# A change to a kernel

A Trainium2 kernel in raw Bass. Each change is traced through the code before it is run; then its result is given, and at the end why.

## The inputs

From the reference program:

~~~python
kernel_name = 'mk_seq_preln_d2_jaxref_r8_9b059a'
~~~

The reference program's inputs, by name, type and shape:

~~~text
L0_attn_x: bfloat16 [1, 2048, 256]
L0_attn_W_qkv: bfloat16 [256, 768]
L0_attn_b_qkv: bfloat16 [768]
L0_attn_W_out: bfloat16 [256, 256]
L0_attn_b_out: bfloat16 [256]
L0_ffn_router_w: float32 [2048, 256]
L0_ffn_router_b: float32 [2048]
L0_ffn_expert_w: float32 [8, 256, 256]
L0_ffn_expert_b: float32 [8, 256]
L1_attn_d_kv_w: float32 [64, 256]
L1_attn_d_kv_b: float32 [64]
L1_attn_u_k_w: float32 [2048, 64]
L1_attn_u_k_b: float32 [2048]
L1_attn_u_v_w: float32 [2048, 64]
L1_attn_u_v_b: float32 [2048]
L1_attn_d_q_w: float32 [64, 256]
L1_attn_d_q_b: float32 [64]
L1_attn_u_q_w: float32 [2048, 64]
L1_attn_u_q_b: float32 [2048]
L1_attn_qr_w: float32 [1024, 64]
L1_attn_qr_b: float32 [1024]
L1_attn_out_w: float32 [256, 2048]
L1_attn_out_b: float32 [256]
L1_ffn_SU_ug: float32 [256]
L1_ffn_SU_dp: float32 [1024]
L1_ffn_Wscale_ug: float32 [2048]
L1_ffn_Wscale_dp: float32 [256]
L1_ffn_W_up: float32 [1024, 256]
L1_ffn_W_gate: float32 [1024, 256]
L1_ffn_W_down: float32 [256, 1024]
~~~

## The kernel

This version passes the check below. Parts that the changes do not touch are left out, as marked.

~~~python
from contextlib import ExitStack
import concourse.bass as bass
import numpy as np
from concourse import mybir
F32 = mybir.dt.float32
BF16 = mybir.dt.bfloat16
F16 = mybir.dt.float16
F32R = mybir.dt.float32r
ACT = mybir.ActivationFunctionType
ALU = mybir.AluOpType
AX_X = mybir.AxisListType.X
P = 128
BANK = 512
EPS = 1e-5
MASKED = -1e30
class Chain:
    def __init__(self, sem):
        self.sem, self.n = sem, 0
    def next(self):
        self.n += 1
        return self.n
# ... lines 22 to 28 left out
def decoder_two_layers(nc, x_in, wq0, bq0, wk0, bk0, wv, bv, wout, bout, rwT, ewT, eb3, c_pick,
                       dlatT, blat, uq, uk, bq, uv, buv, qr1T, qr2T, br1, br2, outwT, outb,
                       su_ug, su_dp, ws_ug, ws_dp, wupT, wgateT, wdownT,
                       c_ident, c_mask, c_blocks, c_had, c_trig, out):
    T, D = x_in.shape[1], x_in.shape[2]
    NT, KD, NB = T // P, D // P, T // BANK
    NH, HD = 16, 16
    E, O = 8, D
    EO = E * O
    C, DH = 64, 128
    INTER = wupT.shape[1]
# ... lines 40 to 47 stand in the diff
        single = [ctx.enter_context(nc.psum_tensor(f"{n}{use}", [P, w * BANK], F32))
                  for n, w in (("psS", 4), ("psT", 1), ("psU", 1), ("psO", 1), ("psP", 1))]
        return single[0], single[1:3], single[3], single[4], [t[:, :].bitcast(BF16) for t in single[1:3]]
    eight = ExitStack()
    psS, psT, psO, psP, psTb = eight_banks(eight, 0)
    dve_step = Chain(sem("dve_step"))
    pool_step = Chain(sem("pool_step"))
    ident = sb(top, "ident", [P, P])
    identb = sb(top, "identb", [P, P], BF16)
    x2 = sb(top, "x2", [P, NT, D])
    rden = sb(top, "rden", [P, 2])
    def norm_tiles(ctx, tag):
        return (sb(ctx, f"stats{tag}", [P, NT, 6]), sb(ctx, f"mv{tag}", [P, NT, 2]), sb(ctx, f"rstd{tag}", [P, NT]))
    def norm_vector(tiles, x, h, var_ready, root_ready, rows_ready):
        stats, mv, rstd = tiles
        for t in range(NT):
            ins = dve.bn_stats(stats[:, t, :], x[:, t, :])
        ins.then_inc(dve_step.sem, 1)
        dve.wait_ge(dve_step.sem, dve_step.next())
        for t in range(NT):
            ins = dve.bn_aggr(mv[:, t, :], stats[:, t, :])
        ins.then_inc(dve_step.sem, 1)
        dve.wait_ge(dve_step.sem, dve_step.next())
        dve.tensor_scalar(rstd[:, :], mv[:, :, 1], EPS, None, ALU.add).then_inc(var_ready, 1)
        dve.wait_ge(root_ready, 1)
        dve.reciprocal(rstd[:, :], rstd[:, :]).then_inc(dve_step.sem, 1)
        dve.wait_ge(dve_step.sem, dve_step.next())
        for t in range(NT):
            dve.tensor_scalar(h[:, t, :], x[:, t, :], mv[:, t, 0:1], rstd[:, t:t + 1],
                              ALU.subtract, ALU.mult).then_inc(rows_ready, 1)
    def norm_scalar(tiles, var_ready, root_ready):
        rstd = tiles[2]
        act.wait_ge(var_ready, 1)
        act.activation(rstd[:, :], rstd[:, :], ACT.Sqrt).then_inc(root_ready, 1)
# ... lines 82 to 84 left out
    def turn_tensor(h, idn, dt, rows_ready, turned, by_vector, by_scalar):
        per = 4 if dt == F32 else 8
        groups = turn_jobs(per)
        for g, group in enumerate(groups):
            bank = psT[g % 2][:, :] if dt == F32 else psTb[g % 2]
            if g >= 2:
                pe.wait_ge((by_vector, by_scalar)[g % 2], g // 2)
            for n, (t, k) in enumerate(group):
                pe.wait_ge(rows_ready, t + 1)
                ins = pe.transpose(bank[:, n * P:(n + 1) * P], h[:, t, k * P:(k + 1) * P], idn)
            ins.then_inc(turned, 1)
        pe.wait_ge(by_vector, len(groups) // 2)
        pe.wait_ge(by_scalar, len(groups) // 2)
    def turn_vector(hT, dt, turned, by_vector):
        per = 4 if dt == F32 else 8
        for g, group in enumerate(turn_jobs(per)):
            bank = psT[g % 2][:, :] if dt == F32 else psTb[g % 2]
            t, k = group[0]
            if g % 2 == 0:
                dve.wait_ge(turned, g + 1)
                dve.tensor_copy(hT[:, k, t * P:(t + per) * P], bank[:, 0:per * P]).then_inc(by_vector, 1)
    def turn_scalar(hT, dt, turned, by_scalar):
        per = 4 if dt == F32 else 8
        for g, group in enumerate(turn_jobs(per)):
            bank = psT[g % 2][:, :] if dt == F32 else psTb[g % 2]
            t, k = group[0]
            if g % 2 == 1:
                act.wait_ge(turned, g + 1)
                act.copy(hT[:, k, t * P:(t + per) * P], bank[:, 0:per * P]).then_inc(by_scalar, 1)
    first_layer = ExitStack()
# ... lines 115 to 119 left out
    def first_attention():
        L = ExitStack()
        norm = norm_tiles(L, 0)
# ... lines 123 to 128 left out
        bq_b, bk_b = (sb(L, f"{n}_b", [P, PAIRS + 1], BF16) for n in ("bq", "bk"))
        bq_f, bk_f = (sb(L, f"{n}_f", [P, PAIRS + 1]) for n in ("bq", "bk"))
# ... lines 131 to 145 left out
        N = ExitStack()
# ... lines 147 to 157 left out
        var_ready, root_ready, rows_ready = sem("a_var"), sem("a_root"), sem("a_rows")
        turned, by_vector, by_scalar = sem("a_turned"), sem("a_byv"), sem("a_bys")
# ... lines 160 to 457 left out
        def gpsimd():
            pool.wait_ge(v_taken, NT)
            for (kind, *at), n in walked(order):
# ... lines 461 to 474 left out
                elif kind == "round":
                    part, = at
                    if part == 2:
                        continue
                    rows = slice(0, 96) if part == 0 else slice(64, 96)
# ... lines 480 to 492 left out
                elif kind == "shift":
# ... lines 494 to 496 left out
                    for h, rows in enumerate((slice(32, 64), slice(96, P))):
                        pool.tensor_tensor(qB[rows, h, c * BANK:(c + 1) * BANK].rearrange("p (r q) -> p r q", r=4),
                                           nmT[rows, c % 2:c % 2 + 1, :].broadcast_to([32, 4, P]), blocks[rows, :, :],
                                           ALU.mult).then_inc(shifted, 1)
                        pool.wait_ge(shifted, 2 * n["shift"] + h + 1)
        def sync():
            sp.dma_start(ident[:, :], c_ident).then_inc(loaded, 16)
            sp.dma_start(x1[:, :, :], x_in[0].rearrange("(t p) d -> p t d", p=P)).then_inc(loaded, 16)
            sp.dma_start(maskf[:, :], c_mask).then_inc(loaded, 16)
            sp.dma_start(rf[:, :, :], rwT.rearrange("(k p) n -> p k n", p=P)).then_inc(loaded_moe, 16)
            sp.dma_start(ef[:, :, :], ewT.rearrange("(k p) n -> p k n", p=P)).then_inc(loaded_moe, 16)
            sp.dma_start(bf[:, :], eb3).then_inc(loaded_moe, 16)
            sp.dma_start(pick[:, :, :], c_pick).then_inc(loaded_moe, 16)
# ... lines 510 to 512 left out
        tensor()
        gpsimd()
# ... lines 515 to 520 stand in the diff
        hB = sb(L, "hB", [P, NT, D], BF16)
        hBT = sb(L, "hBT", [P, KD, T], BF16)
# ... lines 523 to 532 left out
        var_ready, root_ready, rows_ready = sem("m_var"), sem("m_root"), sem("m_rows")
        turned, by_vector, by_scalar = sem("m_turned"), sem("m_byv"), sem("m_bys")
# ... lines 535 to 544 left out
        def tensor():
            turn_tensor(hB, identb[:, :], BF16, rows_ready, turned, by_vector, by_scalar)
            def logits(t):
                if t:
                    pe.wait_ge(logit_taken, 4 * t)
                for j in range(4):
                    cols = slice(j * BANK, (j + 1) * BANK)
# ... lines 552 to 625 left out
        def scalar():
# ... lines 627 to 647 left out
            def scale_experts(t):
# ... lines 649 to 651 left out
                for e in range(E // 2, E):
                    bank = (psO, psP)[e // 2 - 2]
                    act.wait_ge(expert_ready, 4 * t + e // 2 + 1)
                    act.activation(scaled[:, e - E // 2, :], bank[:, (e % 2) * O:(e % 2 + 1) * O], ACT.Copy,
                                   scale=csum[:, t % 2, e:e + 1]).then_inc(scaled_ready, 1)
# ... lines 657 to 666 left out
        def gpsimd():
            def over(t):
# ... lines 669 to 673 left out
                for m in range(2):
                    if t or m:
                        pool.wait_ge(above, 2 * t + m)
                    pool.tensor_tensor(sel[:, b, :, m, :], Lg[:, b, :, :],
                                       two[:, b, m:m + 1, :].broadcast_to([P, E, O]), ALU.subtract).then_inc(above, 1)
            def add_scaled(t):
                pool.wait_ge(mixed, t + 1)
                pool.wait_ge(above, 2 * min(t + 2, NT))
                for e in range(E // 2):
# ... lines 683 to 685 left out
                    pool.tensor_tensor(x2[:, t, :], x2[:, t, :], scaled[:, e, :], ALU.add).then_inc(added, 1)
# ... lines 687 to 692 left out
        scalar()
        tensor()
# ... lines 695 to 902 stand in the diff
        prob = sb(L, "prob", [P, 2, HB])
        parts = sb(L, "parts", [P, RING, 2, HB], F16)
        partsT = sb(L, "partsT", [P, RING, 2, HB // P, P], F16)
        beta_h = sb(L, "beta_h", [P, 1])
        both_sums = sb(L, "both_sums", [P, 2, 2, C])
        ctxp = sb(L, "ctxp", [P, NT, 2, 2 * C], F16)
        ctxT = sb(L, "ctxT", [P, 2, 2 * BATCH, P], F16)
        part = sb(L, "part", [P, D])
# ... lines 911 to 918 left out
        landed = [sem(f"b_landed{s}") for s in range(RING)]
# ... lines 920 to 943 left out
        def tensor():
# ... lines 945 to 961 left out
            def scores(n, g):
# ... lines 963 to 973 left out
                for m in range(2):
                    bank = psS[:, (2 * n + g) % 3, m * BANK:(m + 1) * BANK]
# ... lines 976 to 980 left out
            def context(n, g):
# ... lines 982 to 987 left out
                if g == 0 and outputs(n + 2 - LATER):
                    pe.wait_ge(out_taken, outputs(n + 2 - LATER))
# ... lines 990 to 995 left out
            def output(n):
                if not has_output(n):
                    return
                b, place = batch(n), n % BATCH
                pe.wait_ge(ctx_landed[b % 2], 16 * (b // 2 + 1))
                if n + LATER - 2 >= TILES:
                    pe.wait_ge(ctx_taken, TILES)
                if outputs(n):
# ... lines 1004 to 1010 stand in the diff
            for piece in range(12):
                project(0, piece)
            scores(0, 0)
            scores(0, 1)
            for n in range(TILES + LATER):
# ... lines 1016 to 1018 left out
                context(n - 2, 1)
                output(n - LATER)
# ... lines 1021 to 1032 stand in the diff
                cols = slice(j * BANK, (j + 1) * BANK)
                dve.wait_ge(piece_ready, 12 * head + piece + 1)
                if 4 * head + j:
                    dve.wait_ge(added_up, 4 * head + j)
                dve.scalar_tensor_tensor(out=rot[kind][:, :], in0=psP[:, :], scalar=br[kind][:, head:head + 1],
                                         in1=trig[:, kind, cols], op0=ALU.add, op1=ALU.mult).then_inc(rotated, 1)
            def rest(head, piece):
                slot = q_slot(head, piece // 3)
                dve.wait_ge(folded, 4 * head + piece // 3 + 1)
                dve.scalar_tensor_tensor(out=q_lo[latent, slot, :], in0=psP[latent, :], scalar=beta_h[latent, 0:1],
                                         in1=q_hi[latent, slot, :].bitcast(F32), op0=ALU.add,
                                         op1=ALU.subtract).then_inc(rested, 1)
# ... lines 1045 to 1153 left out
        def gpsimd():
# ... lines 1155 to 1182 left out
            def rest_keys(head, j):
                pool.wait_ge(round_done, 4 * head + j + 1)
                pool.tensor_tensor(k_lo[head % 2][rotary, j * BANK:(j + 1) * BANK], whole[latent, :],
                                   rounded[latent, :].bitcast(F32), ALU.subtract).then_inc(rests_done, 1)
                pool.wait_ge(rests_done, 8 * head + 2 * j + 2)
            def split(n):
                if not 0 <= n < TILES:
                    return
                head, i = divmod(n, NT)
                mean = both_sums[:, n % 2, 0, :]
                mine = slice(head % 2 * C, (head % 2 + 1) * C)
                pool.wait_ge(ctx_taken, n + 1)
                if head >= 2:
                    b = batch(n) - NT // BATCH
                    pool.wait_ge(ctx_landed[b % 2], 16 * (b // 2 + 1))
                pool.tensor_tensor(mean, mean, both_sums[:, n % 2, 1, :], ALU.add).then_inc(ctx_split, 1)
                pool.wait_ge(ctx_split, 3 * n + 1)
                pool.tensor_copy(ctxp[:, i, 0, mine], mean).then_inc(ctx_split, 1)
# ... lines 1201 to 1206 stand in the diff
                pool.wait_ge(out_taken, outputs(n) + 1)
                pool.tensor_tensor(x2[:, n % NT, :], x2[:, n % NT, :], part[:, :], ALU.add).then_inc(out_added, 1)
# ... lines 1209 to 1211 left out
            for j in range(NB):
# ... lines 1213 to 1216 left out
            for n in range(TILES + LATER + 1):
                head, i = n // NT + 1, n % NT
                j, turn = divmod(i - 2, 3)
# ... lines 1220 to 1225 stand in the diff
                if n < TILES:
                    pool.wait_ge(low_done, 2 * n + 1)
                if ahead and 2 <= i <= 13 and turn == 0:
                    add_up(head, j)
                if ahead and 2 <= i <= 13 and turn == 1:
                    rest_queries(head, j, 2 * (n + 1))
                if ahead and 2 <= i <= 13 and turn == 2:
                    rest_keys(head, j)
                split(n - 3)
        def sync():
            def turn_probabilities(n, g):
                s = half_at(n, g)
                sp.wait_ge(low_done, 2 * n + g + 1)
                if turns(n, g) > 1:
                    sp.wait_ge(pv_done, 2 * n + g + 1 - RING)
# ... lines 1241 to 1249 left out
            def turn_contexts(n):
# ... lines 1251 to 1256 left out
                sp.dma_start_transpose(ctxT[:, b % 2, :, :],
                                       ctxp[:, i:i + BATCH, :, :].rearrange("p t a c -> p (t a c)")).then_inc(ctx_landed[b % 2], 16)
# ... lines 1259 to 1273 left out
        nc.all_engine_barrier()
        banks.close()
# ... lines 1276 to 1281 stand in the diff
        hD = sb(L, "hD", [P, NT, D])
        hDT = [sb(L, f"hDT{q}", [P, KD, T], F32R) for q in range(2)]
# ... lines 1284 to 1296 left out
        var_ready, root_ready, rows_ready = sem("f_var"), sem("f_root"), sem("f_rows")
        scales_ready = sem("f_scales")
        up_ready, up_high, up_low = sem("f_up_ready"), sem("f_up_high"), sem("f_up_low")
        butterflied, turned, h_high, h_low = sem("f_butterfly"), sem("f_turned"), sem("f_h_high"), sem("f_h_low")
# ... lines 1301 to 1308 left out
        def sync():
            sp.dma_start(had[:, :, :], c_had.rearrange("s p n -> p s n")).then_inc(loaded, 16)
            for u, w in enumerate((wupT, wgateT)):
                sp.dma_start(wug[:, u, :, :], w.rearrange("(k p) n -> p k n", p=P)).then_inc(loaded, 16)
            sp.dma_start(wdn[:, :, :], wdownT.rearrange("(k p) n -> p k n", p=P)).then_inc(loaded, 16)
            sp.dma_start(su1[:, :], su_ug).then_inc(loaded, 16)
            sp.dma_start(su2[:, :], su_dp).then_inc(loaded, 16)
            sp.dma_start(wsc[:, :, :], ws_ug).then_inc(loaded, 16)
            sp.dma_start(wsd[:, :], ws_dp.partition_broadcast(P)).then_inc(loaded, 16)
            for t in range(NT):
                sp.wait_ge(out_added, t + 1)
                sp.dma_start(out[0, t * P:(t + 1) * P, :], ot[:, t % 2, :]).then_inc(stored[t % 2], 16)
            sp.wait_ge(stored[0], 16 * (NT // 2))
            sp.wait_ge(stored[1], 16 * (NT // 2))
# ... lines 1323 to 1414 left out
        def scalar():
# ... lines 1416 to 1430 left out
            for c in range(NB):
                for m in range(NI):
# ... lines 1433 to 1436 left out
                    act.activation(sg[:, b, :], psS[:, (2 * b + 1) * BANK:(2 * b + 2) * BANK], ACT.Silu,
                                   scale=wsc[:, 1, m:m + 1]).then_inc(silu_done, 1)
        def gpsimd():
            pool.wait_ge(loaded, LOADS)
            src, dst, done = wdn, wdnH, 0
            for h in halvings:
                a, o = (w[:, :, :].rearrange("p (b two h) n -> p b two (h n)", two=2, h=h) for w in (src, dst))
                for side, op in enumerate((ALU.add, ALU.subtract)):
                    if done:
                        pool.wait_ge(butterflied, done)
                    pool.tensor_tensor(o[:, :, side, :], a[:, :, 0, :], a[:, :, 1, :], op).then_inc(butterflied, 1)
                    done += 1
                src, dst = dst, src
        sync()
        vector()
        scalar()
# ... lines 1453 to 1462 stand in the diff
def kernel(**inputs):
    import numpy as np
# ... lines 1465 to 1467 left out
    T, D = a["L0_attn_x"].shape[1:]
    NH, HD, C, DH, E = 16, 16, 64, 128, 8
# ... lines 1470 to 1473 left out
    for name, w, b1 in (("q", W[:, 0:D], b[0:D]), ("k", W[:, D:2 * D], b[D:2 * D])):
        cols = np.zeros((D, NH // 2, 2, 64), w.dtype)
        cols[..., 0:HD] = w.reshape(D, NH // 2, 2, HD)
        rows = np.zeros((NH // 2, 2, 64), w.dtype)
# ... lines 1478 to 1486 left out
    both = np.zeros((3, 32, E * D), np.float32)
# ... lines 1488 to 1535 left out
~~~

## The check

Each version is built for the chip and then run in the instruction-level simulator with its race detector on. The run must end, and the outputs must be finite and agree with the reference within bounds. A version can fail by a data race, a semaphore race, a deadlock, NaN or inf, wrong values, a read of memory that it has not written, or a refusal by the build. The simulator fills memory that was never written with NaN and refuses most reads of bytes that still belong to an earlier tile. The race detector takes semaphore waits and drains, with what follows from them, as order. Queue order serves between TensorE's matmuls and transposes, except in the row-tile case below; on another engine it does not order a compute instruction's write after an earlier compute instruction's read, whatever the distance. It also counts as data races, when nothing orders them, two engines on one PSUM bank and 32-partition quadrant, reads included; two matmuls from different row tiles of one tiling mode into one bank and quadrant; and two Pool instructions in which different Q7 cores both read or both write the same 16 partitions, the cores being counted from each operand's start partition. A wait on an engine's compute instruction covers its earlier compute instructions. Most reads of SBUF or PSUM bytes last written under another tensor's name are refused, padding included.

## Change 1, to the kernel above

~~~diff
--- before.py
+++ after.py
@@ -40,8 +40,8 @@
     NI = INTER // P
     pe, dve, act, pool, sp = nc.tensor, nc.vector, nc.scalar, nc.gpsimd, nc.sync
     top = ExitStack()
-    def sb(ctx, name, shape, dt=F32):
-        return ctx.enter_context(nc.sbuf_tensor(name, shape, dt))
+    def sb(ctx, name, shape, dt=F32, side=None):
+        return ctx.enter_context(nc.sbuf_tensor(name, shape, dt, side=side))
     def sem(name):
         return top.enter_context(nc.semaphore(name))
     def eight_banks(ctx, use):
@@ -515,6 +515,41 @@
         nc.all_engine_barrier()
         M.close()
         L.close()
+    first_attention()
+    early = ExitStack()
+    trig = sb(early, "trig", [P, 2, T], side="right")
+    raw = ExitStack()
+    outw_s = sb(raw, "outw_s", [P, NH, D], side="right")
+    uv_s = sb(raw, "uv_s", [P, NH, C], side="right")
+    buv_s = sb(raw, "buv_s", [P, NH], side="right")
+    outb_s = sb(raw, "outb_s", [P, D], side="right")
+    blat_s = sb(raw, "blat_s", [P, 1], side="right")
+    dlat_s = sb(raw, "dlat_s", [P, KD, P], side="right")
+    uq_s = sb(raw, "uq_s", [P, NH, C], side="right")
+    uk_s = sb(raw, "uk_s", [P, NH, C], side="right")
+    bq_s = sb(raw, "bq_s", [P, NH], side="right")
+    qr_s = [sb(raw, f"qr_s{r}", [P, NH, C], side="right") for r in range(2)]
+    br_s = [sb(raw, f"br_s{r}", [P, NH], side="right") for r in range(2)]
+    second_loaded = sem("l_loaded")
+    SECOND_LOADS = 19 * 16
+    latent, rotary = slice(C, 2 * C), slice(0, C)
+    def load_second_weights():
+        sp.dma_start(outw_s[:, :, :], outwT.rearrange("(h p) n -> p h n", p=P)).then_inc(second_loaded, 16)
+        sp.dma_start(uv_s[:, :, :], uv.rearrange("(h p) n -> p h n", p=P)).then_inc(second_loaded, 16)
+        sp.dma_start(uq_s[:, :, :], uq.rearrange("(h p) n -> p h n", p=P)).then_inc(second_loaded, 16)
+        sp.dma_start(uk_s[:, :, :], uk.rearrange("(h p) n -> p h n", p=P)).then_inc(second_loaded, 16)
+        sp.dma_start(dlat_s[:, :, :], dlatT.rearrange("(k p) n -> p k n", p=P)).then_inc(second_loaded, 16)
+        sp.dma_start(blat_s[:, :], blat).then_inc(second_loaded, 16)
+        sp.dma_start(bq_s[:, :], bq).then_inc(second_loaded, 16)
+        sp.dma_start(buv_s[:, :], buv).then_inc(second_loaded, 16)
+        sp.dma_start(outb_s[:, :], outb.partition_broadcast(P)).then_inc(second_loaded, 16)
+        for rows in (rotary, latent):
+            for r, src in enumerate((qr1T, qr2T)):
+                sp.dma_start(qr_s[r][rows, :, :], src).then_inc(second_loaded, 16)
+            for r, src in enumerate((br1, br2)):
+                sp.dma_start(br_s[r][rows, :], src).then_inc(second_loaded, 16)
+            sp.dma_start(trig[rows, :, :], c_trig.rearrange("r p n -> p r n")).then_inc(second_loaded, 16)
+    load_second_weights()
     def mixture():
         L = ExitStack()
         norm = norm_tiles(L, 1)
@@ -695,208 +730,265 @@
         gpsimd()
         nc.all_engine_barrier()
         L.close()
+    mixture()
+    first_layer.close()
     def second_attention():
         nonlocal psS, psT, psO, psP, psTb, eight
         L = ExitStack()
         SCALE = float(DH + C) ** -0.5
         LIFT = 14.0
         KV_TOP = 1024.0
-        latent, rotary = slice(C, 2 * C), slice(0, C)
         lat_hi = sb(L, "lat_hi", [P, T], F32R)
         lat_lo = sb(L, "lat_lo", [P, T], F32R)
         KW, ONE, REST = 2 * C + 2, C, C + 2
         kv16 = sb(L, "kv16", [P, NT, KW], F16)
-        BT = [sb(L, f"BT{s}", [P, NH // 2, D], BF16) for s in range(3)]
+        BT_all = sb(L, "BT", [P, 3, NH // 2, D], BF16)
+        BT = [BT_all[:, s, :, :] for s in range(3)]
         fold_hi = sb(L, "fold_hi", [C, 1 + NH, C], F32R)
         fold_lo = sb(L, "fold_lo", [C, 1 + NH, C], F32R)
         beta = sb(L, "beta", [P, NH])
         qr_hi = [sb(L, f"qr_hi{r}", [P, NH, C], F32R) for r in range(2)]
         qr_lo = [sb(L, f"qr_lo{r}", [P, NH, C], F32R) for r in range(2)]
         br = [sb(L, f"br{r}", [P, NH]) for r in range(2)]
-        trig = sb(L, "trig", [P, 2, T])
-        def fold_weights():
-            N = ExitStack()
-            norm = norm_tiles(N, 2)
-            outw_s = sb(N, "outw_s", [P, NH, D])
-            uv_s = sb(N, "uv_s", [P, NH, C])
-            buv_s = sb(N, "buv_s", [P, NH])
-            outb_s = sb(N, "outb_s", [P, D])
-            blat_s = sb(N, "blat_s", [P, 1])
-            dlat_s = sb(N, "dlat_s", [P, KD, P])
-            uq_s = sb(N, "uq_s", [P, NH, C])
-            uk_s = sb(N, "uk_s", [P, NH, C])
-            bq_s = sb(N, "bq_s", [P, NH])
-            qr_s = [sb(N, f"qr_s{r}", [P, NH, C]) for r in range(2)]
-            hC = sb(N, "hC", [P, NT, D])
-            hCT = sb(N, "hCT", [P, KD, T])
-            latf = sb(N, "latf", [P, T])
-            lats = sb(N, "lats", [P, T])
-            BTf = sb(N, "BTf", [P, NH // 2, D])
-            top_kv = sb(N, "top_kv", [P, 2])
-            kv_unit = sb(N, "kv_unit", [P, 2])
-            loaded_first, loaded_more = sem("l_first"), sem("l_more")
-            var_ready, root_ready, rows_ready = sem("l_var"), sem("l_root"), sem("l_rows")
-            turned, by_vector, by_scalar = sem("l_turned"), sem("l_byv"), sem("l_bys")
-            lat_ready, lat_split = sem("l_lat_ready"), sem("l_lat_split")
-            kv_ready, kv_taken = sem("l_kv_ready"), sem("l_kv_taken")
-            bt_ready, bt_by_vector, bt_by_scalar = sem("l_bt_ready"), sem("l_bt_v"), sem("l_bt_a")
-            buv_ready, fold_ready, fold_taken, beta_ready = (sem("l_buv"), sem("l_fold"), sem("l_fold_taken"), sem("l_beta"))
-            FIRST, MORE = 6 * 16, 13 * 16
-            def sync():
-                sp.dma_start(dlat_s[:, :, :], dlatT.rearrange("(k p) n -> p k n", p=P)).then_inc(loaded_first, 16)
-                sp.dma_start(blat_s[:, :], blat).then_inc(loaded_first, 16)
-                sp.dma_start(uq_s[:, :, :], uq.rearrange("(h p) n -> p h n", p=P)).then_inc(loaded_more, 16)
-                sp.dma_start(uk_s[:, :, :], uk.rearrange("(h p) n -> p h n", p=P)).then_inc(loaded_more, 16)
-                sp.dma_start(bq_s[:, :], bq).then_inc(loaded_more, 16)
-                for r, src in enumerate((qr1T, qr2T)):
-                    for rows in (rotary, latent):
-                        sp.dma_start(qr_s[r][rows, :, :], src).then_inc(loaded_more, 16)
-                for r, src in enumerate((br1, br2)):
-                    for rows in (rotary, latent):
-                        sp.dma_start(br[r][rows, :], src).then_inc(loaded_more, 16)
-                for rows in (rotary, latent):
-                    sp.dma_start(trig[rows, :, :], c_trig.rearrange("r p n -> p r n")).then_inc(loaded_more, 16)
-                sp.dma_start(outw_s[:, :, :], outwT.rearrange("(h p) n -> p h n", p=P)).then_inc(loaded_first, 16)
-                sp.dma_start(uv_s[:, :, :], uv.rearrange("(h p) n -> p h n", p=P)).then_inc(loaded_first, 16)
-                sp.dma_start(buv_s[:, :], buv).then_inc(loaded_first, 16)
-                sp.dma_start(outb_s[:, :], outb.partition_broadcast(P)).then_inc(loaded_first, 16)
-            def tensor():
-                pe.wait_ge(loaded_first, FIRST)
-                turn_tensor(hC, ident[:, :], F32, rows_ready, turned, by_vector, by_scalar)
-                for j in range(NB):
-                    for k in range(KD):
-                        ins = pe.matmul(psS[:, j * BANK:(j + 1) * BANK], dlat_s[:, k, :], hCT[:, k, j * BANK:(j + 1) * BANK],
-                                        start=(k == 0), stop=(k == KD - 1))
-                ins.then_inc(lat_ready, 1)
-                pe.wait_ge(lat_split, 2)
-                for g in range(NT // 4):
-                    if g:
-                        pe.wait_ge(kv_taken, g)
-                    for m in range(4):
-                        ins = pe.transpose(psT[0][:, m * P:(m + 1) * P], lats[:, (4 * g + m) * P:(4 * g + m + 1) * P], ident[:, :])
-                    ins.then_inc(kv_ready, 1)
-                for h in range(NH):
-                    bank, taken = ((psO, bt_by_vector), (psT[1], bt_by_scalar))[h % 2]
-                    if h >= 2:
-                        pe.wait_ge(taken, h // 2)
-                    pe.matmul(bank[0:C, 0:D], uv_s[:, h, :], outw_s[:, h, :], start=True, stop=True).then_inc(bt_ready, 1)
-                for h in range(NH):
-                    ins = pe.matmul(psP[:, 0:D], buv_s[:, h:h + 1].broadcast_to([P, P]), outw_s[:, h, :],
-                                    start=(h == 0), stop=(h == NH - 1))
-                ins.then_inc(buv_ready, 1)
-                pe.wait_ge(loaded_more, MORE)
-                pe.wait_ge(bt_by_vector, NH // 2)
-                pe.wait_ge(bt_by_scalar, NH // 2)
-                pe.wait_ge(kv_taken, NT // 4)
-                for g in range(2):
-                    for m in range(8):
-                        ins = pe.matmul(psT[g][0:C, m * C:(m + 1) * C], uq_s[:, 8 * g + m, :], uk_s[:, 8 * g + m, :],
-                                        start=True, stop=True)
-                    ins.then_inc(fold_ready, 1)
-                pe.wait_ge(fold_taken, 2)
-                for h in range(NH):
-                    ins = pe.matmul(psP[0:C, h:h + 1], uk_s[:, h, :], bq_s[:, h:h + 1], start=True, stop=True)
-                ins.then_inc(beta_ready, 1)
-            def vector():
-                norm_vector(norm, x2, hC, var_ready, root_ready, rows_ready)
-                dve.wait_ge(loaded_first, FIRST)
-                turn_vector(hCT, F32, turned, by_vector)
-                dve.memset(lats[rotary, :], 0.0)
-                dve.memset(kv16[:, :, ONE:ONE + 1], 1.0)
-                dve.memset(kv16[:, :, ONE + 1:REST], 0.0)
-                dve.wait_ge(lat_ready, 1)
-                dve.tensor_scalar(latf[:, :], psS[:, :], blat_s[:, 0:1], None, ALU.add).then_inc(dve_step.sem, 1)
-                dve.wait_ge(dve_step.sem, dve_step.next())
-                dve.tensor_reduce(top_kv[latent, 0:1], latf[latent, :], AX_X, ALU.max, apply_absolute_value=True).then_inc(dve_step.sem, 1)
-                dve.tensor_copy(lat_hi[:, :], latf[:, :]).then_inc(dve_step.sem, 1)
-                dve_step.next()
-                dve.wait_ge(dve_step.sem, dve_step.next())
-                dve.tensor_scalar(kv_unit[latent, 0:1], top_kv[latent, 0:1], 1e-30, 1.0 / KV_TOP, ALU.max, ALU.mult).then_inc(dve_step.sem, 1)
-                dve.wait_ge(dve_step.sem, dve_step.next())
-                dve.tensor_copy(kv_unit[rotary, 0:1], kv_unit[latent, 0:1])
-                dve.reciprocal(kv_unit[latent, 1:2], kv_unit[latent, 0:1]).then_inc(dve_step.sem, 1)
-                dve.wait_ge(dve_step.sem, dve_step.next())
-                dve.tensor_scalar(lats[latent, :], latf[latent, :], kv_unit[latent, 1:2], None, ALU.mult).then_inc(lat_split, 1)
-                dve.tensor_tensor(lat_lo[:, :], latf[:, :], lat_hi[:, :].bitcast(F32), ALU.subtract).then_inc(lat_split, 1)
-                for g in range(NT // 4):
-                    dve.wait_ge(kv_ready, g + 1)
-                    kv = psT[0][:, :].rearrange("p (m c) -> p m c", c=P)[:, :, C:2 * C]
-                    dve.tensor_copy(kv16[:, 4 * g:4 * g + 4, 0:C], kv).then_inc(dve_step.sem, 1)
-                    dve.wait_ge(dve_step.sem, dve_step.next())
-                    dve.tensor_tensor(kv16[:, 4 * g:4 * g + 4, REST:KW], kv, kv16[:, 4 * g:4 * g + 4, 0:C],
-                                      ALU.subtract).then_inc(kv_taken, 1)
-                for h in range(0, NH, 2):
-                    dve.wait_ge(bt_ready, h + 1)
-                    dve.tensor_copy(BTf[0:C, h // 2, :], psO[0:C, 0:D]).then_inc(bt_by_vector, 1)
-                dve.wait_ge(bt_by_vector, NH // 2)
-                dve.wait_ge(bt_by_scalar, NH // 2)
-                dve.tensor_scalar(BTf[:, :, :], BTf[:, :, :], kv_unit[:, 0:1], None, ALU.mult).then_inc(dve_step.sem, 1)
-                dve.wait_ge(dve_step.sem, dve_step.next())
-                for part in range(3):
-                    dve.tensor_copy(BT[part][:, :, :], BTf[:, :, :]).then_inc(dve_step.sem, 1)
-                    dve.wait_ge(dve_step.sem, dve_step.next())
-                    if part < 2:
-                        dve.tensor_tensor(BTf[:, :, :], BTf[:, :, :], BT[part][:, :, :], ALU.subtract).then_inc(dve_step.sem, 1)
-                        dve.wait_ge(dve_step.sem, dve_step.next())
-                dve.wait_ge(buv_ready, 1)
-                dve.tensor_tensor(outb_s[:, :], psP[:, 0:D], outb_s[:, :], ALU.add).then_inc(dve_step.sem, 1)
-                dve.wait_ge(dve_step.sem, dve_step.next())
-                for t in range(NT):
-                    ins = dve.tensor_tensor(x2[:, t, :], x2[:, t, :], outb_s[:, :], ALU.add)
-                ins.then_inc(dve_step.sem, 1)
-                dve.wait_ge(dve_step.sem, dve_step.next())
-                dve.wait_ge(loaded_more, MORE)
-                for r in range(2):
-                    dve.tensor_scalar(qr_s[r][rotary, :, :], qr_s[r][rotary, :, :], -SCALE, None, ALU.mult)
-                    dve.tensor_scalar(br[r][rotary, :], br[r][rotary, :], -SCALE, None, ALU.mult).then_inc(dve_step.sem, 1)
-                    dve.wait_ge(dve_step.sem, dve_step.next())
-                    dve.tensor_copy(qr_hi[r][:, :, :], qr_s[r][:, :, :]).then_inc(dve_step.sem, 1)
-                    dve.wait_ge(dve_step.sem, dve_step.next())
-                    dve.tensor_tensor(qr_lo[r][:, :, :], qr_s[r][:, :, :], qr_hi[r][:, :, :].bitcast(F32),
-                                      ALU.subtract).then_inc(dve_step.sem, 1)
-                    dve.wait_ge(dve_step.sem, dve_step.next())
-                dve.tensor_scalar(fold_hi[:, 0, :], ident[0:C, 0:C], 0.0, None, ALU.mult)
-                dve.tensor_scalar(fold_lo[:, 0, :], ident[0:C, 0:C], 0.0, None, ALU.mult)
-                for g in range(2):
-                    dve.wait_ge(fold_ready, g + 1)
-                    heads = slice(1 + 8 * g, 9 + 8 * g)
-                    src = psT[g][0:C, :].rearrange("p (h c) -> p h c", c=C)
-                    dve.tensor_scalar(fold_hi[:, heads, :], src, -SCALE, None, ALU.mult).then_inc(dve_step.sem, 1)
-                    dve.wait_ge(dve_step.sem, dve_step.next())
-                    dve.scalar_tensor_tensor(out=fold_lo[:, heads, :], in0=src, scalar=-SCALE,
-                                             in1=fold_hi[:, heads, :].bitcast(F32), op0=ALU.mult,
-                                             op1=ALU.subtract).then_inc(fold_taken, 1)
-                    dve.wait_ge(fold_taken, g + 1)
-                dve.wait_ge(beta_ready, 1)
-                dve.tensor_scalar(beta[latent, :], psP[0:C, 0:NH], -SCALE, None, ALU.mult).then_inc(dve_step.sem, 1)
-                dve.wait_ge(dve_step.sem, dve_step.next())
-            def scalar():
-                norm_scalar(norm, var_ready, root_ready)
-                turn_scalar(hCT, F32, turned, by_scalar)
-                for h in range(1, NH, 2):
-                    act.wait_ge(bt_ready, h + 1)
-                    act.copy(BTf[C:2 * C, h // 2, :], psT[1][0:C, 0:D]).then_inc(bt_by_scalar, 1)
-            sync()
-            vector()
-            scalar()
-            tensor()
-            nc.all_engine_barrier()
-            N.close()
-        fold_weights()
-        QS, RING = 5, 4
+        bias_row = sb(L, "bias_row", [P, D])
+        k_hi = [sb(L, f"k_hi{b}", [P, T], F32R) for b in range(2)]
+        k_lo = [sb(L, f"k_lo{b}", [P, T], F32R) for b in range(2)]
+        wr_hi = [sb(L, f"wr_hi{r}", [P, P], F32R) for r in range(2)]
+        wr_lo = [sb(L, f"wr_lo{r}", [P, P], F32R) for r in range(2)]
         HB = 2 * BANK
-        BATCH, LATER = 4, 9
         eight.close()
         banks = ExitStack()
         psS = banks.enter_context(nc.psum_tensor("psS6", [P, 3, HB], F32))
         psO = banks.enter_context(nc.psum_tensor("psOb", [P, BANK], F32))
         psP = banks.enter_context(nc.psum_tensor("psPb", [P, BANK], F32))
-        k_hi = [sb(L, f"k_hi{b}", [P, T], F32R) for b in range(2)]
-        k_lo = [sb(L, f"k_lo{b}", [P, T], F32R) for b in range(2)]
+        def prepare():
+            N = ExitStack()
+            stats, mv, rstd = norm_tiles(N, 2)
+            minus_mean = sb(N, "minus_mean", [P, NT])
+            scale_col = sb(N, "scale_col", [P, 1])
+            hC = sb(N, "hC", [P, NT, D])
+            hCT = sb(N, "hCT", [P, KD, T])
+            kvs = sb(N, "kvs", [P, T])
+            BTf = BT_all[:, 1:3, :, :].rearrange("p s m n -> p (s m n)").bitcast(F32).rearrange("p (m n) -> p m n", n=D)
+            BTr = hC[:, 0:NH // 2, :]
+            top_kv = sb(N, "top_kv", [P, NB + 1])
+            kv_unit = sb(N, "kv_unit", [P, 2])
+            PER = NT // NB
+            six = [psS[:, b // 2, b % 2 * BANK:(b % 2 + 1) * BANK] for b in range(6)]
+            var_ready, root_ready, mean_ready = sem("l_var"), sem("l_root"), sem("l_mean")
+            rows_v, rows_a = sem("l_rows_v"), sem("l_rows_a")
+            bt_ready, bt_taken, fold_ready, fold_high, fold_low = (sem("l_bt"), sem("l_bt_taken"), sem("l_fold"),
+                                                                   sem("l_fold_high"), sem("l_fold_low"))
+            small_ready, scale_ready, qr_high = sem("l_small"), sem("l_scale"), sem("l_qr_high")
+            turned, turned_v, turned_a = sem("l_turned"), sem("l_turned_v"), sem("l_turned_a")
+            lat_ready, lat_high, lat_kv, lat_low = sem("l_lat"), sem("l_lat_high"), sem("l_lat_kv"), sem("l_lat_low")
+            unit_ready, kv_scaled, kv_ready, kv_high = sem("l_unit"), sem("l_kv_scaled"), sem("l_kv"), sem("l_kv_high")
+            cleared, bt_scaled, bt_rest, bt_mid = sem("l_cleared"), sem("l_bt_scaled"), sem("l_bt_rest"), sem("l_bt_mid")
+            def tensor():
+                pe.wait_ge(second_loaded, SECOND_LOADS)
+                for g in range(8):
+                    m, odd = divmod(g, 2)
+                    if g >= 4:
+                        pe.wait_ge(bt_taken, g - 3)
+                    for s in range(2):
+                        h = 4 * m + 2 * s + odd
+                        ins = pe.matmul(six[g % 4][0:C, s * D:(s + 1) * D], uv_s[:, h, :], outw_s[:, h, :], start=True, stop=True)
+                    ins.then_inc(bt_ready, 1)
+                for g in range(2):
+                    for m in range(8):
+                        ins = pe.matmul(six[4 + g][0:C, m * C:(m + 1) * C], uq_s[:, 8 * g + m, :], uk_s[:, 8 * g + m, :],
+                                        start=True, stop=True)
+                    ins.then_inc(fold_ready, 1)
+                for h in range(NH):
+                    pe.matmul(psP[:, 0:D], buv_s[:, h:h + 1].broadcast_to([P, P]), outw_s[:, h, :],
+                              start=(h == 0), stop=(h == NH - 1))
+                for h in range(NH):
+                    ins = pe.matmul(psP[0:C, D + h:D + h + 1], uk_s[:, h, :], bq_s[:, h:h + 1], start=True, stop=True)
+                ins.then_inc(small_ready, 1)
+                def turn(j):
+                    for k in range(KD):
+                        bank = six[2 * (j % 2) + k]
+                        if j < 2:
+                            pe.wait_ge(bt_taken, 8)
+                        else:
+                            pe.wait_ge((turned_v, turned_a)[k], j - 1)
+                        for m in range(PER):
+                            t = PER * j + m
+                            pe.wait_ge((rows_v, rows_a)[t % 2], t // 2 + 1)
+                            ins = pe.transpose(bank[:, m * P:(m + 1) * P], hC[:, t, k * P:(k + 1) * P], ident[:, :])
+                        ins.then_inc(turned, 1)
+                def latents(j):
+                    pe.wait_ge(turned_v, j + 1)
+                    pe.wait_ge(turned_a, j + 1)
+                    if j < 2:
+                        pe.wait_ge(fold_low, j + 1)
+                    else:
+                        pe.wait_ge(lat_low, j - 1)
+                        pe.wait_ge(lat_kv, j - 1)
+                    for k in range(KD):
+                        ins = pe.matmul(six[4 + j % 2], dlat_s[:, k, :], hCT[:, k, j * BANK:(j + 1) * BANK],
+                                        start=(k == 0), stop=(k == KD - 1))
+                    ins.then_inc(lat_ready, 1)
+                turn(0)
+                for j in range(NB):
+                    if j + 1 < NB:
+                        turn(j + 1)
+                    latents(j)
+                pe.wait_ge(cleared, 1)
+                pe.wait_ge(kv_scaled, 1)
+                for g in range(NB):
+                    for m in range(PER):
+                        t = PER * g + m
+                        ins = pe.transpose(six[g][:, m * P:(m + 1) * P], kvs[:, t * P:(t + 1) * P], ident[:, :])
+                    ins.then_inc(kv_ready, 1)
+            def vector():
+                dve.memset(scale_col[rotary, :], -SCALE)
+                dve.memset(scale_col[latent, :], 1.0).then_inc(scale_ready, 1)
+                for t in range(NT):
+                    ins = dve.bn_stats(stats[:, t, :], x2[:, t, :])
+                ins.then_inc(dve_step.sem, 1)
+                dve.wait_ge(dve_step.sem, dve_step.next())
+                for t in range(NT):
+                    ins = dve.bn_aggr(mv[:, t, :], stats[:, t, :])
+                ins.then_inc(dve_step.sem, 1)
+                dve.wait_ge(dve_step.sem, dve_step.next())
+                dve.tensor_scalar(rstd[:, :], mv[:, :, 1], EPS, None, ALU.add).then_inc(var_ready, 1)
+                dve.wait_ge(root_ready, 1)
+                dve.reciprocal(rstd[:, :], rstd[:, :]).then_inc(dve_step.sem, 1)
+                dve.wait_ge(dve_step.sem, dve_step.next())
+                dve.scalar_tensor_tensor(out=minus_mean[:, :], in0=mv[:, :, 0], scalar=-1.0, in1=rstd[:, :],
+                                         op0=ALU.mult, op1=ALU.mult).then_inc(mean_ready, 1)
+                for t in range(0, NT, 2):
+                    dve.tensor_scalar(hC[:, t, :], x2[:, t, :], mv[:, t, 0:1], rstd[:, t:t + 1],
+                                      ALU.subtract, ALU.mult).then_inc(rows_v, 1)
+                def fold_rest(g):
+                    heads = slice(1 + 8 * g, 9 + 8 * g)
+                    dve.wait_ge(fold_high, g + 1)
+                    dve.scalar_tensor_tensor(out=fold_lo[:, heads, :], in0=six[4 + g][0:C, :].rearrange("p (h c) -> p h c", c=C),
+                                             scalar=-SCALE, in1=fold_hi[:, heads, :].bitcast(F32), op0=ALU.mult,
+                                             op1=ALU.subtract).then_inc(fold_low, 1)
+                def take_turned(j):
+                    dve.wait_ge(turned, 2 * j + 1)
+                    dve.tensor_copy(hCT[:, 0, j * BANK:(j + 1) * BANK], six[2 * (j % 2)]).then_inc(turned_v, 1)
+                def latent_rest(j):
+                    cols = slice(j * BANK, (j + 1) * BANK)
+                    dve.wait_ge(lat_high, j + 1)
+                    dve.scalar_tensor_tensor(out=lat_lo[:, cols], in0=six[4 + j % 2], scalar=blat_s[:, 0:1],
+                                             in1=lat_hi[:, cols].bitcast(F32), op0=ALU.add, op1=ALU.subtract).then_inc(lat_low, 1)
+                    dve.tensor_reduce(top_kv[latent, j:j + 1], lat_hi[latent, cols].bitcast(F32), AX_X, ALU.max,
+                                      apply_absolute_value=True).then_inc(dve_step.sem, 1)
+                    dve_step.next()
+                fold_rest(0)
+                fold_rest(1)
+                for r in range(2):
+                    dve.wait_ge(qr_high, r + 1)
+                    dve.scalar_tensor_tensor(out=qr_lo[r][:, :, :], in0=qr_s[r][:, :, :], scalar=scale_col[:, 0:1],
+                                             in1=qr_hi[r][:, :, :].bitcast(F32), op0=ALU.mult,
+                                             op1=ALU.subtract).then_inc(dve_step.sem, 1)
+                    dve_step.next()
+                    if r == 0:
+                        take_turned(0)
+                for r in range(2):
+                    dve.tensor_scalar(br[r][:, :], br_s[r][:, :], scale_col[:, 0:1], None, ALU.mult).then_inc(dve_step.sem, 1)
+                    dve_step.next()
+                for j in range(NB):
+                    if j + 1 < NB:
+                        take_turned(j + 1)
+                    latent_rest(j)
+                dve.wait_ge(dve_step.sem, dve_step.n)
+                dve.tensor_reduce(top_kv[latent, NB:NB + 1], top_kv[latent, 0:NB], AX_X, ALU.max).then_inc(dve_step.sem, 1)
+                dve.wait_ge(dve_step.sem, dve_step.next())
+                dve.tensor_scalar(kv_unit[latent, 0:1], top_kv[latent, NB:NB + 1], 1e-30, 1.0 / KV_TOP, ALU.max,
+                                  ALU.mult).then_inc(dve_step.sem, 1)
+                dve.wait_ge(dve_step.sem, dve_step.next())
+                dve.reciprocal(kv_unit[latent, 1:2], kv_unit[latent, 0:1]).then_inc(dve_step.sem, 1)
+                dve.tensor_copy(kv_unit[rotary, 0:1], kv_unit[latent, 0:1]).then_inc(unit_ready, 1)
+                dve.wait_ge(dve_step.sem, dve_step.next())
+                dve.wait_ge(lat_kv, NB)
+                dve.tensor_scalar(kvs[latent, :], kvs[latent, :], kv_unit[latent, 1:2], None, ALU.mult).then_inc(kv_scaled, 1)
+                dve.wait_ge(small_ready, 1)
+                dve.tensor_scalar(beta[latent, :], psP[0:C, D:D + NH], -SCALE, None, ALU.mult)
+                dve.tensor_tensor(bias_row[:, :], psP[:, 0:D], outb_s[:, :], ALU.add)
+                for g in range(NB):
+                    dve.wait_ge(kv_high, g + 1)
+                    kv = six[g].rearrange("p (m c) -> p m c", c=P)[:, :, C:2 * C]
+                    ins = dve.tensor_tensor(kv16[:, PER * g:PER * (g + 1), REST:KW], kv, kv16[:, PER * g:PER * (g + 1), 0:C],
+                                            ALU.subtract)
+                dve.wait_ge(bt_scaled, 1)
+                dve.scalar_tensor_tensor(out=BTr, in0=BTf, scalar=kv_unit[:, 0:1], in1=BT[0],
+                                         op0=ALU.mult, op1=ALU.subtract).then_inc(bt_rest, 1)
+                dve.wait_ge(bt_mid, 1)
+                dve.tensor_tensor(BT[2], BTr, BT[1], ALU.subtract).then_inc(dve_step.sem, 1)
+                dve.wait_ge(dve_step.sem, dve_step.next())
+            def scalar():
+                act.wait_ge(second_loaded, SECOND_LOADS)
+                act.wait_ge(scale_ready, 1)
+                for r in range(2):
+                    act.activation(qr_hi[r][:, :, :], qr_s[r][:, :, :], ACT.Copy, scale=scale_col[:, 0:1]).then_inc(qr_high, 1)
+                for g in range(8):
+                    m, odd = divmod(g, 2)
+                    act.wait_ge(bt_ready, g + 1)
+                    act.copy(BTf[odd * C:(odd + 1) * C, 2 * m:2 * m + 2, :],
+                             six[g % 4][0:C, :].rearrange("p (s n) -> p s n", n=D)).then_inc(bt_taken, 1)
+                for g in range(2):
+                    act.wait_ge(fold_ready, g + 1)
+                    act.activation(fold_hi[:, 1 + 8 * g:9 + 8 * g, :], six[4 + g][0:C, :].rearrange("p (h c) -> p h c", c=C),
+                                   ACT.Copy, scale=-SCALE).then_inc(fold_high, 1)
+                act.wait_ge(var_ready, 1)
+                act.activation(rstd[:, :], rstd[:, :], ACT.Sqrt).then_inc(root_ready, 1)
+                act.wait_ge(mean_ready, 1)
+                for t in range(1, NT, 2):
+                    act.activation(hC[:, t, :], x2[:, t, :], ACT.Identity, bias=minus_mean[:, t:t + 1],
+                                   scale=rstd[:, t:t + 1]).then_inc(rows_a, 1)
+                def take_turned(j):
+                    act.wait_ge(turned, 2 * j + 2)
+                    act.copy(hCT[:, 1, j * BANK:(j + 1) * BANK], six[2 * (j % 2) + 1]).then_inc(turned_a, 1)
+                def latent_high(j):
+                    cols = slice(j * BANK, (j + 1) * BANK)
+                    act.wait_ge(lat_ready, j + 1)
+                    act.activation(lat_hi[:, cols], six[4 + j % 2], ACT.Identity, bias=blat_s[:, 0:1]).then_inc(lat_high, 1)
+                    act.activation(kvs[latent, cols], six[4 + j % 2][latent, :], ACT.Identity,
+                                   bias=blat_s[latent, 0:1]).then_inc(lat_kv, 1)
+                take_turned(0)
+                for j in range(NB):
+                    if j + 1 < NB:
+                        take_turned(j + 1)
+                    latent_high(j)
+                act.wait_ge(unit_ready, 1)
+                for g in range(NB):
+                    act.wait_ge(kv_ready, g + 1)
+                    act.copy(kv16[:, PER * g:PER * (g + 1), 0:C],
+                             six[g].rearrange("p (m c) -> p m c", c=P)[:, :, C:2 * C]).then_inc(kv_high, 1)
+                act.activation(BT[0], BTf, ACT.Copy, scale=kv_unit[:, 0:1]).then_inc(bt_scaled, 1)
+                act.wait_ge(bt_rest, 1)
+                act.copy(BT[1], BTr).then_inc(bt_mid, 1)
+            def gpsimd():
+                pool.memset(kv16[:, :, ONE:ONE + 1], 1.0)
+                pool.memset(kv16[:, :, ONE + 1:REST], 0.0)
+                pool.memset(kvs[rotary, :], 0.0).then_inc(cleared, 1)
+                for j in range(NB):
+                    cols = slice(j * BANK, (j + 1) * BANK)
+                    pool.wait_ge(lat_high, j + 1)
+                    pool.wait_ge(lat_low, j + 1)
+                    for b in range(2):
+                        for dst, src in ((k_hi[b], lat_hi), (k_lo[b], lat_lo)):
+                            if pool_step.n:
+                                pool.wait_ge(pool_step.sem, pool_step.n)
+                            pool.tensor_copy(dst[latent, cols], src[latent, cols].bitcast(F32)).then_inc(pool_step.sem, 1)
+                            pool_step.next()
+                pool.wait_ge(pool_step.sem, pool_step.n)
+            vector()
+            scalar()
+            tensor()
+            gpsimd()
+            nc.all_engine_barrier()
+            N.close()
+            raw.close()
+        prepare()
+        QS, RING = 5, 4
+        BATCH, LATER = 4, 9
         q_hi = sb(L, "q_hi", [P, QS, BANK], F32R)
         q_lo = sb(L, "q_lo", [P, QS, BANK], F32R)
-        wr_hi = [sb(L, f"wr_hi{r}", [P, P], F32R) for r in range(2)]
-        wr_lo = [sb(L, f"wr_lo{r}", [P, P], F32R) for r in range(2)]
         rot = [sb(L, f"rot{r}", [P, BANK]) for r in range(2)]
         whole = sb(L, "whole", [P, BANK])
         rounded = sb(L, "rounded", [P, BANK], F32R)
@@ -1004,7 +1096,7 @@
                     pe.wait_ge(out_taken, outputs(n))
                 terms = [(0, 2), (1, 1), (0, 1), (1, 0), (0, 0)]
                 for s, (a, w) in enumerate(terms):
-                    ins = pe.matmul(psO[:, BANK // 2:BANK], ctxT[:, b % 2, 2 * place + a, :], BT[w][:, n // (2 * NT), :],
+                    ins = pe.matmul(psO[:, BANK // 2:BANK], ctxT[:, b % 2, 2 * place + a, :], BT_all[:, w, n // (2 * NT), :],
                                     start=(s == 0), stop=(s == len(terms) - 1))
                 ins.then_inc(out_ready, 1)
             pe.wait_ge(filled, 1)
@@ -1021,12 +1113,10 @@
                 if n < TILES and piece_at(n) is not None:
                     project(n // NT + 1, piece_at(n))
         def vector():
-            for b in range(2):
-                dve.tensor_copy(k_hi[b][latent, :], lat_hi[latent, :].bitcast(F32))
-                dve.tensor_copy(k_lo[b][latent, :], lat_lo[latent, :].bitcast(F32)).then_inc(dve_step.sem, 1)
-                dve.wait_ge(dve_step.sem, dve_step.next())
             for w in (*wr_hi, *wr_lo):
                 ins = dve.tensor_scalar(w[:, :], ident[:, :], 0.0, None, ALU.mult)
+            dve.tensor_scalar(fold_hi[:, 0, :], ident[0:C, 0:C], 0.0, None, ALU.mult)
+            ins = dve.tensor_scalar(fold_lo[:, 0, :], ident[0:C, 0:C], 0.0, None, ALU.mult)
             ins.then_inc(filled, 1)
             def rotate(head, piece):
                 j, kind = divmod(piece, 3)
@@ -1201,6 +1291,9 @@
                 pool.wait_ge(ctx_split, 3 * n + 2)
                 pool.tensor_tensor(ctxp[:, i, 1, mine], mean, ctxp[:, i, 0, mine], ALU.subtract).then_inc(ctx_split, 1)
                 pool.wait_ge(ctx_split, 3 * n + 3)
+            def add_bias(t):
+                pool.tensor_tensor(x2[:, t, :], x2[:, t, :], bias_row[:, :], ALU.add).then_inc(pool_step.sem, 1)
+                pool.wait_ge(pool_step.sem, pool_step.next())
             def add(n):
                 if not has_output(n):
                     return
@@ -1220,6 +1313,8 @@
                 ahead = n < TILES and head < NH
                 if n < TILES:
                     pool.wait_ge(low_done, 2 * n)
+                if n < NT:
+                    add_bias(n)
                 add(n - LATER - 1)
                 if ahead and i == 14 and head + 1 < NH:
                     take_weights(head + 1)
@@ -1276,6 +1371,8 @@
         eight = ExitStack()
         psS, psT, psO, psP, psTb = eight_banks(eight, 1)
         L.close()
+        early.close()
+    second_attention()
     def gated():
         L = ExitStack()
         norm = norm_tiles(L, 3)
@@ -1453,10 +1550,6 @@
         tensor()
         gpsimd()
         L.close()
-    first_attention()
-    mixture()
-    first_layer.close()
-    second_attention()
     gated()
     eight.close()
     top.close()
~~~

### Trace

1. Hunks in order.
- `sb` gains `side`.
- After `first_attention()`, `trig` and the raw weights are placed on the right side. 19 loads go on `second_loaded`, issued before `mixture()`.
- `fold_weights` becomes `prepare`. It uses six banks `six[b]` of `psS6` plus `psPb`, and new semaphores. `BTf` aliases `BT[1:3]` and `BTr` aliases `hC`.
- The Pool engine now fills `k_hi`/`k_lo` and the constants of `kv16` and `kvs`.
- `output` indexes `BT_all`.
- The `fold_*[:, 0, :]` zeroing moves under `filled`.
- The output bias becomes `bias_row`, added by Pool in `add_bias`.
- The call order moves.

2. Do the loads add up to the constant? Nine single loads come first. Each of two row halves then adds two `qr_s`, two `br_s` and one `trig`, which is 10. The total of 19 matches `SECOND_LOADS = 19 * 16`. PE and ACT wait for it. DVE reads `qr_s`, `br_s`, `blat_s` and `outb_s` only after `dve.wait_ge(qr_high, r + 1)`, and ACT's increment there follows ACT's load wait.

3. Space during `prepare`, with T=2048, D=256, NT=16.
- Printed top tensors: 512+256+16384+8 = 17160.
- L: 16384 (lat) + 4160 (kv16) + 12288 (BT) + 8704 (fold) + 64 + 16384 (qr) + 128 + 1024 (bias_row) + 32768 (k) + 2048 (wr) = 93952.
- N: 384+128+64+64+4+16384+16384+8192+20+8 = 41632.
- Right side: 16384 (trig) + 39172 (raw).
- The sum is 208300, against about 208 KiB, so it fits by about 4,530 before padding.

In the later phase, printed tensors after `prepare` add 83972. That gives 17160+93952+16384+83972 = 211468, leaving about 1,360. Growth over the passing version there is only the 1024 of `bias_row`. Lines 911 to 918 are left out, so the remainder cannot be settled. `mixture`'s total cannot be formed either.

4. Bt matmuls. At g=0, bank 0 takes heads 0 and 2. At g=4 bank 0 is reused after `bt_taken` 1, and at g=7 bank 3 after 4. Head h=4m+2s+odd lands in `BTf[odd*C.., 2m+s]`, which is h//2. The second `start=True` in a bank clears bits only; the PSUM page says data stay. `psP` columns 0:D hold the buv group and D+h the beta columns. The group is complete before the later starts, and both are read after `small_ready`.

5. Fold banks 4 and 5. ACT reads, increments `fold_high`, and only then does DVE read the bank. ACT has no further read of that bank until `latent_high`. PE overwrites it after `fold_low` j+1, which implies ACT's read. This closes.

6. Turns. At j=0, banks 0 and 1 wait `bt_taken` 8. At j=2 they wait `turned_v`/`turned_a` at 1, and at j=3 banks 2 and 3 wait 2. DVE waits `turned` 2j+1 and ACT 2j+2, matching two increments per j. Row t=0 needs `rows_v` 1, t=1 needs `rows_a` 1, t=15 needs `rows_a` 8. `rstd` reaches ACT through `mean_ready`, after the reciprocal was waited on.

7. Latents, first trip. PE fills `six[4]` and raises `lat_ready` to 1. ACT then issues two instructions:
`act.activation(lat_hi[:, cols], six[4 + j % 2], ...).then_inc(lat_high, 1)`
`act.activation(kvs[latent, cols], six[4 + j % 2][latent, :], ...).then_inc(lat_kv, 1)`
DVE does `dve.wait_ge(lat_high, j + 1)` and then reads `in0=six[4 + j % 2]` on all 128 partitions. Is DVE's read ordered against ACT's second read of the same bank, partitions 64 to 127? `lat_high` belongs to the first activation, and a wait on it covers that activation and ACT's earlier compute instructions, not its later ones. The kvs activation comes later.

8. Could another wait supply that order? Before `latent_rest(0)` DVE runs `take_turned(1)`, which waits `turned` 3. PE's turn(1) depends on `bt_taken` and the rows, not on `lat_kv`. DVE's first wait on `lat_kv` is `dve.wait_ge(lat_kv, NB)`, after all four `latent_rest` calls. In the other direction ACT never waits `lat_low` before the kvs read; its waits are `turned` and `lat_ready`.

For j=2, PE waits `lat_low` 1 and `lat_kv` 1, which orders reuse of the bank and not the pair inside one trip. At j=3, bank 5 has the same pair and nothing follows it on PE. So ACT-read and DVE-read on bank 4, quadrants 2 and 3, are unordered. The PSUM page of the Trainium skill says a ScalarE read together with a VectorE read on one bank and quadrant raises `PSUM_COLLISION`. Here both are released by the end of the first activation, so overlap is likely as well as permitted.

9. Pool in `prepare`. `pool.memset(kv16[:, :, ONE:ONE + 1], 1.0)` starts at partition 0, so core 4 writes 64-79. The first `pool.tensor_copy(dst[latent, cols], ...)` starts at partition 64, so by the check's counting core 0 writes 64-79. Its waits are `lat_high`, `lat_low` and an old `pool_step` value if any. `cleared` is waited on only by PE, after the latents, so no path orders the memsets before the copy. This is a second unordered pair of the same class. The copies among themselves are chained by `pool_step`.

10. Kv and BT tail. PE waits `kv_scaled`. DVE scales `kvs` after `lat_kv` 4 and `unit_ready`'s predecessors. Banks 0-3 were drained by both `turned_*` waits. ACT raises `kv_high` before DVE reads `six[g]`, and ACT's next read is another bank. Bank 4 and 5 are not used here.

`BT[0]` is scaled, then `bt_scaled`, and `BTr` overwrites `hC` after every transpose, because `lat_high` 4 implies them. `BT[1]` overwrites half of `BTf` after `bt_rest`, and `BT[2]` the other half after `bt_mid`. These close.

11. Deadlock. PE's `turn(j+1)` precedes `latents(j)`, and ACT and DVE likewise take j+1 before the latent work of j. `latents(2)` needs `lat_low` 1 and `lat_kv` 1, and both precede `take_turned(3)` on neither engine's blocked path: `turn(3)` needs `turned_*` 2, supplied by `take_turned(1)`. No cycle appears. `filled` is raised by the last of the fold zeroings, which covers the wr fills.

12. Weighing. Values, counts and liveness agree. The unseen space remainder is a modest risk of refusal. The ACT and DVE reads of `six[4 + j % 2]` have no order in any trip, on every schedule. The Pool memset-and-copy pair is a further one, behind it. The expected outcome is a data race report, a PSUM bank conflict at the first `latent_rest`.

Verdict before the run: it fails with a data race (chance of passing: 7 in 100).

### Result

The version failed with a data race.

~~~text
PsumBankConflict: PSUM bank conflict (core 0): DVE READ(psS6) and the earlier Activation READ(psS6) both use PSUM bank 4, partitions 64-95, and nothing orders them: the earlier instruction is Activation instruction #818 and engine DVE is only synchronized with Activation instructions through #817.
Prior Instruction I-12343 : ACT Activation out=[dt.float32@kvs_set+131072:[[2048, 64], [1, 512]]] in=[dt.float32@psS6_set+198656:[[3072, 64], [1, 512]], dt.float32@blat_s_set+64:[[1, 64], [1, 1]], 1, 0] func=ActivationFunctionType.Identity  update:S[l_lat_kv]++1
Current Instruction I-12261 : DVE TensorScalarPtr wait:S[l_lat_high]>=1 out=[dt.float32r@lat_lo_set:[[2048, 128], [1, 512]]] in=[dt.float32@psS6_set+2048:[[3072, 128], [1, 512]], dt.float32@blat_s_set:[[1, 128], [1, 1]], dt.float32@lat_hi_set:[[2048, 128], [1, 512]]] op0=AluOpType.add reverse0=False op1=AluOpType.subtract reverse1=False apply_transpose=False is_tensor_scalar_addr=False is_scalar_tensor_tensor=True is_tensor_tensor_scan=False negate_second_output=False  update:S[l_lat_low]++1
~~~

## Trying a fix

Steps 7 and 8 found this fault: Activation #818 is the `kvs` activation that raises `lat_kv`, while DVE's `lat_high` wait reaches only #817. `latent_rest` must wait on `lat_kv` instead. Step 9's unordered Pool memset-and-copy pair needs a wait on `cleared`.

~~~diff
--- before.py
+++ after.py
@@ -873,5 +873,5 @@
                 def latent_rest(j):
                     cols = slice(j * BANK, (j + 1) * BANK)
-                    dve.wait_ge(lat_high, j + 1)
+                    dve.wait_ge(lat_kv, j + 1)
                     dve.scalar_tensor_tensor(out=lat_lo[:, cols], in0=six[4 + j % 2], scalar=blat_s[:, 0:1],
                                              in1=lat_hi[:, cols].bitcast(F32), op0=ALU.add, op1=ALU.subtract).then_inc(lat_low, 1)
@@ -967,4 +967,5 @@
                 pool.memset(kv16[:, :, ONE + 1:REST], 0.0)
                 pool.memset(kvs[rotary, :], 0.0).then_inc(cleared, 1)
+                pool.wait_ge(cleared, 1)
                 for j in range(NB):
                     cols = slice(j * BANK, (j + 1) * BANK)
~~~

`lat_kv` at `j + 1` follows both ACT reads of the bank, and its wait also covers the earlier write of `lat_hi`. ACT raises it without waiting for `lat_low`, so no cycle arises. The wait on `cleared` covers all three memsets before Pool's copies at partition 64. No tensor or count changes. A later fault could still show in `prepare` or in the main loop around `add_bias`, where some lines are left out. Chance of passing: 66 in 100.

The patched version passed the check.

The run confirms the two waits together; the patched version was not run on a chip. The patch cures the bank conflict and gives up the overlap of DVE's read with ACT's `kvs` read. The Pool wait was not tested alone. ACT has no wait of its own on `lat_low`, as the forecast says; from j=2, though, `lat_ready` follows PE's `pe.wait_ge(lat_low, j - 1)`. That is an earlier trip's count, so no cycle arises.

## Why change 1 failed

The check's text decides the case: two engines on one PSUM bank and quadrant need an order, reads included, and a wait on an engine's compute instruction covers that instruction and its earlier compute instructions, not its later ones. It also counts two Pool instructions whose different Q7 cores write the same 16 partitions. The old `fold_weights` had neither pair: ACT did not read the latent bank, and DVE made the memsets and the key copies.

On a chip. The PSUM page states that a ScalarE read and a VectorE read overlapping on one bank and quadrant raise `PSUM_COLLISION` and mostly return wrong data.

The trace in hindsight. The trace's forecast was right. Steps 7 and 8 decided it and hold: they name both activations, the wait on `lat_high` and the absence of any wait on `lat_kv` before `latent_rest`.

The sums of step 3 recount to 208300 and 211468, leaving about 4,530 and about 1,360 bytes. Its doubt rested on left-out lines, and the runs settle that the build accepted the space.

Step 9's second pair, the full-height `kv16` memsets against the copies starting at partition 64, was not reported by any run. The patched version puts a wait on `cleared` between them in the same try, so no run shows that pair alone.

To carry over. When one engine gains a second read of a PSUM bank that another engine also reads, check that the two engines' accesses to each quadrant they share are ordered, in either direction. Where the other engine is to come after the reads, its wait must reach the last of them, not only the first.
